# A change to a kernel

A Trainium2 kernel in raw Bass. Each change is traced through the code before it is run; then its result is given, and at the end why.

## The inputs

From the reference program:

~~~python
kernel_name = 'mk_conv_preact_d2_conv_nchw256_r2_2fc7af'
~~~

The reference program's inputs, by name, type and shape:

~~~text
x: float32 [4, 128, 48, 48]
L0_conv_w_offset: float32 [27, 128, 3, 3]
L0_conv_b_offset: float32 [27]
L0_conv_w_conv: float32 [128, 128, 3, 3]
L0_conv_b_conv: float32 [128]
L0_conv_gamma: float32 [128]
L0_conv_beta: float32 [128]
L1_conv_weight: float32 [128, 128, 3, 3]
L1_conv_bias: float32 [128]
~~~

## The kernel

This version passes the check below.

~~~python
import concourse.bass as bass
from concourse import mybir
from contextlib import ExitStack
F32 = mybir.dt.float32
I32 = mybir.dt.int32
ALU = mybir.AluOpType
ACT = mybir.ActivationFunctionType
P = 128
B, H, W = 4, 48, 48
HW = H * W
TAPS = 9
PW = W + 2
TILES = 3
CP = TILES * P
ROWS = CP // W
CHUNKS = HW // CP
ALL = B * CHUNKS
GROUP = 4
EPS = 1e-5
SIDE = H + 1
TABLE = SIDE * SIDE
ROUND = 12582912.0
NEWTON = 3
RSTEPS = 4 + 2 * NEWTON
LERPS = 3 * TILES
STEPS = 15
SHORT_STEPS = 12
BY_TILE = (0, ALL - 1)
TAP_SETS = ((0, 1, 2), (3, 4, 5), (6, 7, 8))
LAST_SETS = ((0, 1, 2), (3, 4, 5), (6, 7), (8,))
TILE_ROWS = 3
LERP = 3
LEAD = 4
PAUSE_EVERY, PAUSE_UNIT = 3, 1
SUMS, TURNS = 5, 3
IMAGES = 2
def copy_lag(c):
    return 1 if c in BY_TILE else 3
def conv_lag(c):
    return 1 if c in BY_TILE else 2
def conv_place(n, part):
    if n == 1:
        return 0, part
    return (n - 1, 0) if part == 2 else (n - 2, len(items(n - 2)) - 2 + part)
def turn_place(n):
    return (0, 3) if n == 1 else (n - 1, 1)
def index_place(n):
    return (0, 4) if n == 1 else (n - 1, 2)
def items(c):
    if c not in BY_TILE:
        return [[(k, t) for t in range(TILES)] for k in range(TAPS)]
    return [[(k, t) for k in taps] for t in range(TILES) for taps in (LAST_SETS if (c, t) == (ALL - 1, TILES - 1) else TAP_SETS)]
def first_item(c):
    return sum(len(items(i)) for i in range(c))
def pauses_to(c, i):
    n = first_item(c) + i + 1
    return n // PAUSE_EVERY if n % PAUSE_EVERY == 0 and n < first_item(ALL) - 1 else 0
def units_before(c, i):
    return c * TAPS * TILES + sum(len(units) for units in items(c)[:i])
def all_items():
    return [(c, i) for c in range(ALL) for i in range(len(items(c)))]
def last_use(c, unit):
    return next(i for i, units in enumerate(items(c)) if unit in units)
def part_count(c):
    return c + 2
def pos_step(part):
    return (SHORT_STEPS + (part - 1) * STEPS if part else 0) + 2
def landed(c, i):
    return 16 * sum(len(items(e)[i]) - (1 if pauses_to(e, i) else 0) for e in range(c + 1) if i < len(items(e)))
BANDS = 4
BR = H // BANDS
BP = BR * W
HB = BP // 2
HALF = W // 2
INV_EXTRA = (1, 3)
XN_PARTS = 3
X0 = (0, 1, 2, 4, CHUNKS)
BAND_ORDER = (1, 0, 3, 2)
MIX = 4
def build(nc, x_d, tab_d, woff_d, wconv_d, w1_d, boff_d, par_d, grid_d, out_d):
    with ExitStack() as ctx:
        def sb(name, shape, dt=F32):
            return ctx.enter_context(nc.sbuf_tensor(name, shape, dt))
        def ps(name):
            return ctx.enter_context(nc.psum_tensor(name, [P, 512], F32))
        def sem(name):
            return ctx.enter_context(nc.semaphore(name))
        x = sb("x", [P, B * HW])
        o = sb("o", [P, B * HW])
        xn = sb("xn", [P, IMAGES * PW, PW])
        g = sb("g", [P, TAPS, TILES, 4, P])
        mixed = g[:].rearrange("p k t q c -> p (k t q c)")[:, 0:MIX * PW * HALF].rearrange("p (m r w) -> p m r w", m=MIX, w=HALF)
        acc = sb("acc", [P, SUMS, TILES, P])
        cols = sb("cols", [P, TURNS, CP])
        woff = sb("woff", [P, TAPS, 27])
        wconv = sb("wconv", [P, TAPS, P])
        wcs = sb("wcs", [P, 2, TAPS, P])
        w1 = sb("w1", [P, TAPS, P])
        w1_rows = w1[:].rearrange("p (y x) c -> p y x c", x=3)
        w_mix = sb("w_mix", [P, 9, P])
        w_plus, w_minus, w_outer = (w_mix[:, i:i + 3, :] for i in (0, 3, 6))
        boff = sb("boff", [27, 1])
        params = sb("params", [P, 4])
        grid = sb("grid", [P, CHUNKS, TILES, 18])
        ident = sb("ident", [P, P])
        gavg = sb("gavg", [P, P])
        om = sb("om", [27, CP])
        mask = sb("mask", [P, TILES, 9])
        pos = sb("pos", [P, TILES, 18])
        low = sb("low", [P, TILES, 18])
        less_frac = sb("less_frac", [P, TILES, 18])
        rest = sb("rest", [P, TILES, 18])
        edge = sb("edge", [P, TILES, 18])
        inside = sb("inside", [P, TILES, 18])
        vm = sb("vm", [P, TILES, 9])
        vsum = sb("vsum", [P, TILES, 9])
        vt = sb("vt", [9, CP])
        ut = sb("ut", [9, 2, P])
        my = sb("my", [P, 2, TILES, 9])
        row = sb("row", [P, TILES, 9])
        idx = sb("idx", [P, 2, TILES, 9], I32)
        wt = sb("wt", [P, 2, 4, TILES, 9])
        bst = sb("bst", [P, 2 * BANDS, 6])
        mv = sb("mv", [P, 2])
        dev = sb("dev", [P, 2])
        gscale = sb("gscale", [P, 2 * B])
        gshift = sb("gshift", [P, 2 * B, 17])
        ost = sb("ost", [P, ALL, 6])
        last_stats = sb("last_stats", [P, 15])
        omv = sb("omv", [P, 2])
        wz = sb("wz", [P, TILES, 9])
        rq = sb("rq", [P, 4])
        eps = sb("eps", [P, 1])
        std = sb("std", [P, 2 * B + 1])
        bna = sb("bna", [P, 4])
        OMT = ps("OMT")
        VU = ps("VU")
        TP = (ps("TP0"), ps("TP1"))
        CO = (ps("CO0"), ps("CO1"))
        PA = (ps("PA0"), ps("PA1"))
        OM, OT, ST = OMT[0:27, 0:CP], OMT[:, CP:CP + 96], OMT[:, 500:502]
        VT, UT = VU[0:9, 0:CP], VU[0:9, CP:CP + P]
        MX = ((OMT, VU, *TP), (*CO, *PA))
        x0_in = [sem(f"x0{i}_in") for i in range(4)]
        xr_in = [sem(f"x{b}_in") for b in range(1, B)]
        wo_in = sem("wo_in")
        gr_in = sem("gr_in")
        wc_in = sem("wc_in")
        w1_in = sem("w1_in")
        consts = sem("consts")
        stats_in = sem("stats_in")
        dev_ready = sem("dev_ready")
        group_sums = sem("group_sums")
        gn_ready = sem("gn_ready")
        group_terms = sem("group_terms")
        xn_ready = sem("xn_ready")
        wcs_ready = sem("wcs_ready")
        u_summed = sem("u_summed")
        u_copied = sem("u_copied")
        om_ready = sem("om_ready")
        om_copied = sem("om_copied")
        om_turned = sem("om_turned")
        mask_ready = sem("mask_ready")
        idx_ready = sem("idx_ready")
        wt_ready = sem("wt_ready")
        v_ready = sem("v_ready")
        v_turned = sem("v_turned")
        v_copied = sem("v_copied")
        paused = sem("paused")
        gathered = [sem(f"gathered{i}") for i in range(max(len(items(c)) for c in range(ALL)))]
        scaled = sem("scaled")
        lerped = sem("lerped")
        turned = sem("turned")
        copied = sem("copied")
        conved = sem("conved")
        out_copied = sem("out_copied")
        index_step = sem("index_step")
        rsqrt_step = sem("rsqrt_step")
        bn_terms = sem("bn_terms")
        warm = sem("warm")
        std_ready = sem("std_ready")
        inv_ready = sem("inv_ready")
        bn_ready = sem("bn_ready")
        w_mixed = sem("w_mixed")
        relued = sem("relued")
        added = sem("added")
        summed = sem("summed")
        normed = sem("normed")
        mixed0 = sem("mixed0")
        mixed_ready = sem("mixed_ready")
        conv1 = sem("conv1")
        unmixed = sem("unmixed")
        finished = sem("finished")
        stored = sem("stored")
        block = ctx.enter_context(nc.Block())
        def interior(t, row, rows):
            return t[:, row:row + rows, 1:1 + W]
        def scale_of(n):
            return gscale[:, n:n + 1]
        def shift_of(n):
            return gshift[:, n, 8:9]
        def rows_of(t, start, n):
            return t[:, start:start + n].rearrange("p (r w) -> p r w", w=W)
        def co_bank(c, t):
            return CO[(c + t) % 2] if c == ALL - 1 and c in BY_TILE else CO[c % 2]
        def add_band(eng, b, j):
            s = b * HW + j * BP
            return eng.tensor_tensor(x[:, s:s + BP], x[:, s:s + BP], o[:, s:s + BP], ALU.add)
        def mix(eng, b, h, m):
            first, rows = (0, BR + 2) if h == 0 else (h * BR + 2, BR)
            src = xn[:, b % IMAGES * PW + first:b % IMAGES * PW + first + rows, :]
            d0, d2 = src[:, :, 0:W:2], src[:, :, 2:PW:2]
            d1, d3 = src[:, :, 1:W:2], src[:, :, 3:PW:2]
            p, q, op = ((d0, d2, ALU.subtract), (d1, d2, ALU.add), (d2, d1, ALU.subtract), (d1, d3, ALU.subtract))[m]
            return eng.tensor_tensor(mixed[:, m, first:first + rows, :], p, q, op)
        @block.sync
        def _(sp):
            for i in (0, 2):
                sp.dma_start(x[:, X0[i] * CP:X0[i + 1] * CP], x_d[:, 0, X0[i] * CP:X0[i + 1] * CP]).then_inc(x0_in[i], 16)
            sp.dma_start(woff[:], woff_d).then_inc(wo_in, 16)
            sp.dma_start(boff[:], boff_d).then_inc(wo_in, 16)
            sp.dma_start(grid[:], grid_d).then_inc(gr_in, 16)
            sp.dma_start(wconv[:], wconv_d).then_inc(wc_in, 16)
            sp.dma_start(params[:], par_d).then_inc(wc_in, 16)
            for b in range(1, B):
                if b > 1:
                    sp.wait_ge(xr_in[b - 2], 16)
                sp.dma_start(x[:, b * HW:(b + 1) * HW], x_d[:, b]).then_inc(xr_in[b - 1], 16)
            sp.dma_start(w1[:], w1_d).then_inc(w1_in, 16)
            for n in range(B * BANDS):
                sp.wait_ge(finished, 2 * n + 2)
                sp.dma_start(out_d[:, n * BP:(n + 1) * BP], x[:, n * BP:(n + 1) * BP]).then_inc(stored, 16)
            sp.wait_ge(stored, 16 * B * BANDS)
        @block.gpsimd
        def _(pl):
            xn4 = xn[:].rearrange("p (b r) w -> p b r w", b=IMAGES)
            pl.memset(wz[:], 0.0).then_inc(consts, 1)
            pl.memset(eps[:], EPS).then_inc(consts, 1)
            pl.memset(last_stats[:, 0:1], float(B * HW - 2 * P)).then_inc(consts, 1)
            pl.memset(gshift[:], 0.0).then_inc(consts, 1)
            pl.memset(gavg[:], 1.0 / GROUP).then_inc(consts, 1)
            pl.memset(ident[:], 0.0).then_inc(consts, 1)
            gv = gavg[:].rearrange("p (a b) -> p a b", b=GROUP)
            pl.wait_ge(consts, 5)
            pl.affine_select(out=gv, in_=gv, compare_op=ALU.is_ge, fill=0.0, base=0,
                             pattern=[[-GROUP, P // GROUP], [0, GROUP]], channel_multiplier=1).then_inc(consts, 1)
            pl.wait_ge(consts, 7)
            pl.affine_select(out=gv, in_=gv, compare_op=ALU.is_ge, fill=0.0, base=GROUP - 1,
                             pattern=[[GROUP, P // GROUP], [0, GROUP]], channel_multiplier=-1).then_inc(consts, 1)
            pl.affine_select(out=ident[:], in_=ident[:], compare_op=ALU.not_equal, fill=1.0, base=0,
                             pattern=[[-1, P]], channel_multiplier=1).then_inc(consts, 1)
            pl.memset(xn4[:, :, 0:PW:PW - 1, :], 0.0).then_inc(consts, 1)
            pl.memset(xn4[:, :, 1:1 + H, 0:PW:PW - 1], 0.0).then_inc(consts, 1)
            for c in range(ALL):
                pl.wait_ge(idx_ready, 1 if c == 0 else part_count(c))
                for i, units in enumerate(items(c)):
                    if c == 0 and i == len(TAP_SETS):
                        pl.wait_ge(idx_ready, 2)
                    if c:
                        used = max(last_use(c - 1, unit) for unit in units)
                        if i < len(items(c - 1)):
                            used = max(used, i)
                        pl.wait_ge(lerped, units_before(c - 1, used + 1) * LERP)
                    if first_item(c) + i >= LEAD:
                        pl.wait_ge(turned, first_item(c) + i - LEAD + 1)
                    for n, (k, t) in enumerate(units):
                        pl.indirect_dma_start(
                            out=g[:, k, t].rearrange("p q c -> p (q c)"), out_offset=None, in_=tab_d,
                            in_offset=bass.IndirectOffsetOnAxis(ap=idx[:, c % 2, t, k:k + 1], axis=0),
                        ).then_inc(paused if n == PAUSE_UNIT and pauses_to(c, i) else gathered[i], 16)
                    if pauses_to(c, i):
                        pl.wait_ge(paused, 16 * pauses_to(c, i))
            def add(b):
                for j in range(0, BANDS, 2):
                    pl.wait_ge(relued, b * BANDS + (BAND_ORDER.index(j) + 1))
                    add_band(pl, b, j).then_inc(added, 1)
            def mix_band(b, h):
                pl.wait_ge(normed, b * BANDS + (h + 1))
                if b:
                    pl.wait_ge(conv1, MIX * ((b - 1) * BANDS + min(h + 2, BANDS)))
                for m in range(MIX):
                    mix(pl, b, h, m).then_inc(mixed_ready, 1)
            add(0)
            for b in range(B - 1):
                mix_band(b, 1)
                mix_band(b, 2)
                add(b + 1)
                mix_band(b, 3)
                mix_band(b + 1, 0)
            for h in range(1, BANDS):
                mix_band(B - 1, h)
        @block.tensor
        def _(pe):
            def group_mean(n):
                pe.wait_ge(group_terms, 2 * n + 1)
                nc.tensor.matmul(ST[:, 0:1], gavg[:], mv[:, 0:1], start=True, stop=True).then_inc(group_sums, 1)
            def group_var(n):
                pe.wait_ge(group_terms, 2 * n + 2)
                nc.tensor.matmul(ST[:, 1:2], gavg[:], dev[:, 1:2], start=True, stop=True).then_inc(group_sums, 1)
            def shift_sums(b):
                pe.wait_ge(gn_ready, b + 1)
                for k in range(TAPS):
                    last = nc.tensor.matmul(UT, gshift[:, b, 8 - k:17 - k], wconv[:, k, :], start=(k == 0), stop=(k == TAPS - 1))
                last.then_inc(u_summed, 1)
            def warm_up(n):
                for _ in range(n):
                    nc.tensor.matmul(PA[0][:, 0:P], gavg[:], gavg[:], start=True, stop=True)
            def offset_conv(c, taps=range(TAPS), first=0, rows=ROWS):
                row = c // CHUNKS % IMAGES * PW + c % CHUNKS * ROWS + first
                for k in taps:
                    last = nc.tensor.matmul(OM[:, first * W:(first + rows) * W], woff[:, k, :],
                                            xn[:, row + k // 3:row + k // 3 + rows, k % 3:k % 3 + W],
                                            start=(k == 0), stop=(k == TAPS - 1))
                if taps[-1] == TAPS - 1:
                    last.then_inc(om_ready, 1)
            def turn_offsets(part, tiles=range(TILES)):
                pe.wait_ge(om_copied, part + 1)
                for t in tiles:
                    last = nc.tensor.transpose(OT[:, 32 * t:32 * t + 27], om[:, t * P:(t + 1) * P], ident[0:27, 0:27])
                last.then_inc(om_turned, 1)
            def turn_v(c):
                pe.wait_ge(v_ready, c + 1)
                for t in range(TILES):
                    last = nc.tensor.transpose(VT[:, t * P:(t + 1) * P], vsum[:, t, :], ident[:])
                last.then_inc(v_turned, 1)
            def conv_shift(c, t, lo, hi):
                if c == ALL - 1:
                    pe.wait_ge(out_copied, c + t - 1)
                elif c > 1:
                    pe.wait_ge(out_copied, c - 1)
                pe.wait_ge(u_copied, c // CHUNKS + 1)
                pe.wait_ge(v_copied, c + 1)
                nc.tensor.matmul(co_bank(c, t)[:, lo:hi], ut[:, c // CHUNKS % 2, :], vt[:, lo:hi], start=True, stop=False)
            def conv_item(c, i):
                units = items(c)[i]
                s = first_item(c) + i
                runs = [(k, t, P) for k, t in units] if c in BY_TILE else [(units[0][0], 0, CP)]
                if i == 0:
                    pe.wait_ge(wcs_ready, c // CHUNKS + 1)
                for n, (k, t, size) in enumerate(runs):
                    if k == 0:
                        conv_shift(c, t, t * P, t * P + size)
                    if n == 0:
                        pe.wait_ge(copied, s + 1)
                    last = nc.tensor.matmul(co_bank(c, t)[:, t * P:t * P + size], wcs[:, c // CHUNKS % 2, k, :], cols[:, s % TURNS, n * P:n * P + size],
                                            start=False, stop=(k == TAPS - 1))
                last.then_inc(conved, 1)
            def turn_item(c, i):
                units = items(c)[i]
                s = first_item(c) + i
                pe.wait_ge(lerped, units_before(c, i + 1) * LERP)
                if s > 1:
                    pe.wait_ge(copied, s - 1)
                for n in range(len(units)):
                    last = nc.tensor.transpose(TP[s % 2][:, n * P:(n + 1) * P], acc[:, s % SUMS, n, :], ident[:])
                last.then_inc(turned, 1)
            pe.wait_ge(consts, 8)
            warm_up(14)
            group_mean(0)
            warm_up(2)
            group_var(0)
            warm_up(7)
            pe.wait_ge(wo_in, 32)
            pe.wait_ge(xn_ready, 1)
            offset_conv(0, first=0, rows=TILE_ROWS)
            pe.wait_ge(consts, 9)
            turn_offsets(0, (0,))
            pe.wait_ge(mask_ready, 1)
            pe.wait_ge(xn_ready, 2)
            offset_conv(0, first=TILE_ROWS, rows=ROWS - TILE_ROWS)
            turn_offsets(1, (1, 2))
            pe.wait_ge(wc_in, 32)
            shift_sums(0)
            pe.wait_ge(u_copied, 1)
            turn_v(0)
            order = all_items()
            convs = 0
            for c in range(ALL):
                b, j = c // CHUNKS + 1, c % CHUNKS
                ahead = c + 1 < ALL
                prep = b < B
                for k in range(len(items(c))):
                    for n in range(c + 1, min(c + 3, ALL)):
                        for part in range(3):
                            if conv_place(n, part) != (c, k):
                                continue
                            if part == 0:
                                pe.wait_ge(wt_ready, part_count(n - 1))
                                pe.wait_ge(xn_ready, 2 * (n // CHUNKS) + XN_PARTS)
                            offset_conv(n, range(3 * part, 3 * part + 3))
                    turn_item(c, k)
                    while convs <= first_item(c) + k - conv_lag(c):
                        conv_item(*order[convs])
                        convs += 1
                    if ahead and turn_place(c + 1) == (c, k):
                        turn_offsets(part_count(c + 1) - 1)
                    if ahead and k == 6:
                        if prep and j >= 4:
                            pe.wait_ge(u_copied, b + 1)
                        turn_v(c + 1)
                    if prep and (j, k) == (2, 3):
                        pe.wait_ge(wt_ready, part_count(c + 1))
                        group_mean(b)
                    if prep and (j, k) == (2, 6):
                        group_var(b)
                    if prep and (j, k) == (4, 2):
                        pe.wait_ge(v_copied, c + 1)
                        shift_sums(b)
            for item in order[convs:]:
                conv_item(*item)
            warm_up(12)
            pe.wait_ge(relued, 1)
            warm_up(10)
            def layer1_band(n, h, stats=None):
                if n > 1:
                    pe.wait_ge(finished, 2 * (n - 1))
                for m in range(MIX):
                    if n == 0:
                        pe.wait_ge(mixed0, m + 1)
                    else:
                        pe.wait_ge(mixed_ready, MIX * (n - 1) + m + 1)
                    for ky in range(3):
                        w = (w1_rows[:, ky, 0], w_plus[:, ky], w_minus[:, ky], w1_rows[:, ky, 2])[m]
                        r = h * BR + ky
                        last = nc.tensor.matmul(MX[h % 2][m][:, 0:HB], w, mixed[:, m, r:r + BR, :], start=(ky == 0), stop=(ky == 2))
                    last.then_inc(conv1, 1)
                    if stats is not None and m == 0:
                        group_mean(stats)
                    if stats is not None and m == 2:
                        group_var(stats)
            pe.wait_ge(w_mixed, 4)
            group_mean(B)
            group_var(B)
            for b in range(B):
                for h in range(BANDS):
                    layer1_band(b * BANDS + h, h, b + B + 1 if h == 2 and b + 1 < B else None)
        @block.scalar
        def _(act):
            def norm_xn(b, part):
                first, last = (((0, TILE_ROWS + 1), (TILE_ROWS + 1, ROWS + 1), (ROWS + 1, H)) if b == 0 else ((0, ROWS + 1), (ROWS + 1, H)))[part]
                act.wait_ge(gn_ready, b + 1)
                nc.scalar.activation(interior(xn, b % IMAGES * PW + 1 + first, last - first), rows_of(x, b * HW + first * W, (last - first) * W),
                                     ACT.Identity, scale=scale_of(b), bias=shift_of(b)).then_inc(xn_ready, 1)
            def scale_weights(b):
                act.wait_ge(gn_ready, b + 1)
                act.wait_ge(wc_in, 32)
                if b > 1:
                    act.wait_ge(conved, first_item((b - 1) * CHUNKS))
                nc.scalar.activation(wcs[:, b % 2].rearrange("p k c -> p (k c)"), wconv[:].rearrange("p k c -> p (k c)"),
                                     ACT.Copy, scale=scale_of(b)).then_inc(wcs_ready, 1)
            def copy_u(b):
                act.wait_ge(u_summed, b + 1)
                nc.scalar.activation(ut[:, b % 2, :], UT, ACT.Copy).then_inc(u_copied, 1)
            def copy_offsets(part, lo=0, hi=CP):
                act.wait_ge(om_ready, part + 1)
                nc.scalar.activation(om[:, lo:hi], OM[:, lo:hi], ACT.Identity, bias=boff[:]).then_inc(om_copied, 1)
            def masks(part, lo=0, hi=TILES):
                act.wait_ge(om_turned, part + 1)
                act.wait_ge(index_step, pos_step(part))
                nc.scalar.activation(mask[:, lo:hi], OT.rearrange("p (t n) -> p t n", n=32)[:, lo:hi, 18:27], ACT.Sigmoid).then_inc(mask_ready, 1)
            def deviation_of(n):
                act.wait_ge(group_sums, 2 * n + 2)
                nc.scalar.activation(std[:, n:n + 1], ST[:, 1:2], ACT.Sqrt, bias=eps[:]).then_inc(std_ready, 1)
            def copy_v(c):
                act.wait_ge(v_turned, c + 1)
                if c:
                    act.wait_ge(conved, first_item(c - 1) + (1 if c - 1 not in BY_TILE else (TILES - 1) * len(TAP_SETS) + 1))
                nc.scalar.activation(vt[:], VT, ACT.Copy).then_inc(v_copied, 1)
            def copy_cols(c, i):
                size = len(items(c)[i]) * P
                s = first_item(c) + i
                act.wait_ge(turned, s + 1)
                if s >= TURNS:
                    act.wait_ge(conved, s - TURNS + 1)
                nc.scalar.activation(cols[:, s % TURNS, 0:size], TP[s % 2][:, 0:size], ACT.Copy).then_inc(copied, 1)
            def copy_out_tile(t):
                lo, hi = t * P, (t + 1) * P
                act.wait_ge(conved, first_item(ALL) if t == TILES - 1 else first_item(ALL - 1) + (t + 1) * len(TAP_SETS))
                nc.scalar.activation(o[:, (ALL - 1) * CP + lo:(ALL - 1) * CP + hi], co_bank(ALL - 1, t)[:, lo:hi],
                                     ACT.Identity, bias=params[:, 0:1]).then_inc(out_copied, 1)
            def copy_out(c):
                act.wait_ge(conved, first_item(c + 1))
                nc.scalar.activation(o[:, c * CP:(c + 1) * CP], CO[c % 2][:, 0:CP], ACT.Identity, bias=params[:, 0:1]).then_inc(out_copied, 1)
            def scale_item(c, i):
                s = first_item(c) + i
                act.wait_ge(gathered[i], landed(c, i))
                if pauses_to(c, i):
                    act.wait_ge(paused, 16 * pauses_to(c, i))
                if s > 1:
                    act.wait_ge(lerped, (units_before(c, i - 1) if i else units_before(c - 1, len(items(c - 1)) - 1)) * LERP)
                for n, (k, t) in enumerate(items(c)[i]):
                    nc.scalar.activation(PA[s % 2][:, n * P:(n + 1) * P], g[:, k, t, 0, :], ACT.Copy,
                                         scale=wt[:, c % 2, 0, t, k:k + 1]).then_inc(scaled, 1)
            for i in (1, 3):
                act.dma_start(x[:, X0[i] * CP:X0[i + 1] * CP], x_d[:, 0, X0[i] * CP:X0[i + 1] * CP]).then_inc(x0_in[i], 16)
            act.wait_ge(consts, 2)
            nc.scalar.activation(mask[:, 0, 0:1], wz[:, 0, 0:1], ACT.Sqrt, bias=eps[:])
            deviation_of(0)
            act.wait_ge(consts, 11)
            norm_xn(0, 0)
            nc.scalar.activation(mask[:, 2], wz[:, 2], ACT.Sigmoid).then_inc(warm, 1)
            norm_xn(0, 1)
            act.wait_ge(wo_in, 32)
            copy_offsets(0, 0, TILE_ROWS * W)
            masks(0, 0, 1)
            norm_xn(0, 2)
            copy_offsets(1, TILE_ROWS * W, CP)
            masks(1, 1, TILES)
            copy_u(0)
            act.wait_ge(wt_ready, 1)
            scale_item(0, 0)
            scale_weights(0)
            copy_v(0)
            order = all_items()
            copies = 0
            for c in range(ALL):
                b, j = c // CHUNKS + 1, c % CHUNKS
                ahead = c + 1 < ALL
                prep = b < B
                act.wait_ge(wt_ready, part_count(c))
                for k in range(1 if c == 0 else 0, len(items(c))):
                    scale_item(c, k)
                    while copies <= first_item(c) + k - copy_lag(c):
                        copy_cols(*order[copies])
                        copies += 1
                    if c and k == (1 if c in BY_TILE else 5):
                        copy_out(c - 1)
                    if c == ALL - 1 and k == 3:
                        nc.scalar.activation(rq[:, 0:1], eps[:], ACT.Sqrt, bias=eps[:]).then_inc(warm, 1)
                    if c == ALL - 1 and k in (4, 7):
                        copy_out_tile(k // len(TAP_SETS) - 1)
                    if ahead and turn_place(c + 1) == (c, k):
                        copy_offsets(part_count(c + 1) - 1)
                    if ahead and index_place(c + 1) == (c, k):
                        masks(part_count(c + 1) - 1)
                    if ahead and k == 7:
                        copy_v(c + 1)
                    if prep and (j, k) == (3, 7):
                        norm_xn(b, 0)
                    if prep and (j, k) == (4, 0):
                        norm_xn(b, 1)
                    if prep and (j, k) == (4, 2):
                        scale_weights(b)
                    if prep and (j, k) == (4, 5):
                        copy_u(b)
            for item in order[copies:]:
                copy_cols(*item)
            copy_out_tile(TILES - 1)
            def relu(b):
                for j in BAND_ORDER:
                    ob = o[:, b * HW + j * BP:b * HW + (j + 1) * BP]
                    nc.scalar.activation(ob, ob, ACT.Relu, scale=bna[:, 0:1], bias=bna[:, 1:2]).then_inc(relued, 1)
            def normalise(b):
                act.wait_ge(gn_ready, b + B + 1)
                for h in range(BANDS):
                    first, last = (h * BR + 1 if h else 0), min((h + 1) * BR + 1, H)
                    if b >= IMAGES:
                        if b > IMAGES or h:
                            act.wait_ge(mixed_ready, MIX * ((b - IMAGES) * BANDS + h))
                        else:
                            act.wait_ge(mixed0, MIX)
                    nc.scalar.activation(interior(xn, b % IMAGES * PW + first + 1, last - first), rows_of(x, b * HW + first * W, (last - first) * W),
                                         ACT.Identity, scale=scale_of(b + B), bias=shift_of(b + B)).then_inc(normed, 1)
            act.wait_ge(bn_terms, ALL + 6)
            nc.scalar.activation(std[:, 2 * B:], omv[:, 1:2], ACT.Sqrt, bias=eps[:]).then_inc(std_ready, 1)
            act.wait_ge(bn_ready, 2)
            for b in range(B):
                relu(b)
                deviation_of(b + B)
                normalise(b)
        @block.vector
        def _(dve):
            def rsqrt(n, out, var):
                done = [0]
                def step(ins):
                    done[0] += 1
                    ins.then_inc(rsqrt_step, 1)
                    dve.wait_ge(rsqrt_step, n * RSTEPS + done[0])
                v, y, t, nv = (rq[:, i:i + 1] for i in range(4))
                nc.vector.tensor_scalar(nv, var, EPS, -0.5, ALU.add, ALU.mult).then_inc(rsqrt_step, 1)
                done[0] += 1
                step(nc.vector.tensor_scalar(v, var, EPS, None, ALU.add))
                step(nc.vector.tensor_scalar(t.bitcast(I32), v.bitcast(I32), 1, None, ALU.arith_shift_right))
                step(nc.vector.tensor_scalar(y.bitcast(I32), t.bitcast(I32), -1.0, float(0x5F3759DF), ALU.mult, ALU.add))
                for i in range(NEWTON):
                    step(nc.vector.tensor_scalar(t, y, y, nv, ALU.mult, ALU.mult))
                    step(nc.vector.scalar_tensor_tensor(out if i == NEWTON - 1 else y, t, 1.5, y, ALU.add, ALU.mult))
            stats_done = [0]
            def aggregate(slots):
                dve.wait_ge(stats_in, stats_done[0])
                nc.vector.bn_aggr(mv[:], bst[:, 0:slots].rearrange("p a b -> p (a b)")).then_inc(group_terms, 1)
            def deviation(n):
                dve.wait_ge(group_sums, 2 * n + 1)
                dve.wait_ge(group_terms, 2 * n + 1)
                nc.vector.tensor_tensor(dev[:, 0:1], mv[:, 0:1], ST[:, 0:1], ALU.subtract).then_inc(dev_ready, 1)
                dve.wait_ge(dev_ready, n + 1)
                nc.vector.scalar_tensor_tensor(dev[:, 1:2], dev[:, 0:1], dev[:, 0:1], mv[:, 1:2], ALU.mult, ALU.add).then_inc(group_terms, 1)
            stds = [0]
            def inverse_std(n, out):
                stds[0] += 1
                dve.wait_ge(std_ready, stds[0])
                nc.vector.reciprocal(out, std[:, n:n + 1]).then_inc(inv_ready, 1)
                dve.wait_ge(inv_ready, stds[0] + INV_EXTRA[stds[0] > 1])
            def group_scale_std(n):
                inverse_std(n, scale_of(n))
                nc.vector.scalar_tensor_tensor(shift_of(n), ST[:, 0:1], -1.0, scale_of(n), ALU.mult, ALU.mult).then_inc(gn_ready, 1)
            def group_scale(n, nr):
                dve.wait_ge(group_sums, 2 * n + 2)
                rsqrt(nr, scale_of(n), ST[:, 1:2])
                nc.vector.scalar_tensor_tensor(shift_of(n), ST[:, 0:1], -1.0, scale_of(n), ALU.mult, ALU.mult).then_inc(gn_ready, 1)
            def statistics(b):
                for j in range(CHUNKS):
                    if b == 0 and j in X0:
                        dve.wait_ge(x0_in[X0.index(j)], 16)
                    nc.vector.bn_stats(bst[:, j, :], x[:, b * HW + j * CP:b * HW + (j + 1) * CP]).then_inc(stats_in, 1)
                stats_done[0] += CHUNKS
                aggregate(CHUNKS)
            steps = [0]
            def indices(c, part, lo=0, hi=TILES):
                def step(ins):
                    steps[0] += 1
                    ins.then_inc(index_step, 1)
                    dve.wait_ge(index_step, steps[0])
                assert steps[0] + 2 == pos_step(part)
                s = steps[0]
                b, j = divmod(c, CHUNKS)
                ot = OT.rearrange("p (t n) -> p t n", n=32)
                n = slice(lo, hi)
                mv_y, mv_x = less_frac[:, n, 0:9], less_frac[:, n, 9:18]
                dve.wait_ge(om_turned, part + 1)
                nc.vector.scalar_tensor_tensor(low[:, n], ot[:, n, 0:18], -0.5, grid[:, j, n], ALU.add, ALU.add).then_inc(index_step, 1)
                nc.vector.scalar_tensor_tensor(pos[:, n], grid[:, j, n], -ROUND, ot[:, n, 0:18], ALU.add, ALU.add).then_inc(index_step, 1)
                dve.wait_ge(index_step, s + 1)
                nc.vector.tensor_scalar(low[:, n], low[:, n], ROUND - 1.0, ROUND + H - 1.0, ALU.max, ALU.min).then_inc(index_step, 1)
                dve.wait_ge(index_step, s + 2)
                nc.vector.tensor_scalar(pos[:, n], pos[:, n], -1.0, float(H), ALU.max, ALU.min).then_inc(index_step, 1)
                dve.wait_ge(index_step, s + 3)
                nc.vector.tensor_scalar(row[:, n], low[:, n, 0:9], -ROUND, float(SIDE), ALU.add, ALU.mult).then_inc(index_step, 1)
                dve.wait_ge(index_step, s + 5)
                nc.vector.scalar_tensor_tensor(idx[:, c % 2, n], low[:, n, 9:18], float(b * TABLE + SIDE + 1) - ROUND, row[:, n], ALU.add, ALU.add).then_inc(idx_ready, 1)
                nc.vector.scalar_tensor_tensor(less_frac[:, n], low[:, n], -ROUND, pos[:, n], ALU.add, ALU.subtract).then_inc(index_step, 1)
                steps[0] = s + 6
                dve.wait_ge(index_step, s + 6)
                step(nc.vector.tensor_scalar(rest[:, n], less_frac[:, n], 1.0, None, ALU.add))
                dve.wait_ge(mask_ready, part + 1)
                nc.vector.tensor_tensor(my[:, 0, n], mask[:, n], rest[:, n, 0:9], ALU.mult).then_inc(index_step, 1)
                steps[0] += 1
                step(nc.vector.scalar_tensor_tensor(my[:, 1, n], mask[:, n], -1.0, mv_y, ALU.mult, ALU.mult))
                for q in range(4):
                    if q % 2:
                        last = nc.vector.scalar_tensor_tensor(wt[:, c % 2, q, n], my[:, q // 2, n], -1.0, mv_x, ALU.mult, ALU.mult)
                    else:
                        last = nc.vector.tensor_tensor(wt[:, c % 2, q, n], my[:, q // 2, n], rest[:, n, 9:18], ALU.mult)
                    if q < 3:
                        last.then_inc(index_step, 1)
                        steps[0] += 1
                last.then_inc(wt_ready, 1)
                if hi < TILES:
                    return
                step(nc.vector.tensor_scalar(edge[:], pos[:], -1.0, float(H), ALU.mult, ALU.add))
                step(nc.vector.scalar_tensor_tensor(inside[:], pos[:], 1.0, edge[:], ALU.add, ALU.min))
                step(nc.vector.scalar_tensor_tensor(vm[:], inside[:, :, 0:9], 1.0, mask[:], ALU.min, ALU.mult))
                if c:
                    dve.wait_ge(v_turned, c)
                nc.vector.scalar_tensor_tensor(vsum[:], inside[:, :, 9:18], 1.0, vm[:], ALU.min, ALU.mult).then_inc(v_ready, 1)
            def tile_statistics(t):
                dve.wait_ge(out_copied, ALL + t)
                out = last_stats[:, 3 + 6 * (t - 1):9 + 6 * (t - 1)] if t else ost[:, ALL - 1, :]
                lo = (ALL - 1) * CP + t * P
                nc.vector.bn_stats(out, o[:, lo:lo + P]).then_inc(bn_terms, 1)
            def out_statistics(c):
                dve.wait_ge(out_copied, c + 1)
                nc.vector.bn_stats(ost[:, c, :], o[:, c * CP:(c + 1) * CP]).then_inc(bn_terms, 1)
            def lerp_item(c, i):
                units = items(c)[i]
                s = first_item(c) + i
                done = units_before(c, i)
                dve.wait_ge(gathered[i], landed(c, i))
                if pauses_to(c, i):
                    dve.wait_ge(paused, 16 * pauses_to(c, i))
                dve.wait_ge(scaled, done + len(units))
                for q in range(1, 4):
                    for n, (k, t) in enumerate(units):
                        if q > 1:
                            dve.wait_ge(lerped, done * LERP + (q - 2) * len(units) + n + 1)
                        if q == 3 and n == 0 and s >= SUMS:
                            dve.wait_ge(turned, s - SUMS + 1)
                        a = PA[s % 2][:, n * P:(n + 1) * P]
                        nc.vector.scalar_tensor_tensor(acc[:, s % SUMS, n, :] if q == 3 else a, g[:, k, t, q, :],
                                                       wt[:, c % 2, q, t, k:k + 1], a, ALU.mult, ALU.add).then_inc(lerped, 1)
            statistics(0)
            deviation(0)
            y, t, nv = (rq[:, i:i + 1] for i in range(1, 4))
            dve.wait_ge(group_sums, 2)
            dve.wait_ge(std_ready, 1)
            nc.vector.tensor_scalar(nv, ST[:, 1:2], EPS, -0.5, ALU.add, ALU.mult).then_inc(inv_ready, 1)
            inverse_std(0, y)
            nc.vector.tensor_scalar(t, y, y, nv, ALU.mult, ALU.mult).then_inc(inv_ready, 1)
            dve.wait_ge(inv_ready, 3)
            nc.vector.scalar_tensor_tensor(scale_of(0), t, 1.5, y, ALU.add, ALU.mult).then_inc(inv_ready, 1)
            dve.wait_ge(inv_ready, 4)
            nc.vector.scalar_tensor_tensor(shift_of(0), ST[:, 0:1], -1.0, scale_of(0), ALU.mult, ALU.mult).then_inc(gn_ready, 1)
            dve.wait_ge(gr_in, 16)
            dve.wait_ge(warm, 1)
            indices(0, 0, 0, 1)
            indices(0, 1, 1, TILES)
            for c in range(ALL):
                b, j = c // CHUNKS + 1, c % CHUNKS
                prep = b < B
                for k in range(len(items(c))):
                    lerp_item(c, k)
                    if c and k == (2 if c in BY_TILE else 7):
                        out_statistics(c - 1)
                    if c == ALL - 1 and k == 4:
                        tile_statistics(0)
                    if c == ALL - 1 and k == 5:
                        dve.wait_ge(bn_terms, ALL)
                        nc.vector.bn_aggr(omv[:], ost[:].rearrange("p a b -> p (a b)")).then_inc(bn_terms, 1)
                    if c == ALL - 1 and k == 6:
                        dve.wait_ge(bn_terms, ALL + 1)
                        nc.vector.tensor_scalar(last_stats[:, 1:2], omv[:, 0:1], 1.0, None, ALU.mult).then_inc(bn_terms, 1)
                        nc.vector.tensor_scalar(last_stats[:, 2:3], omv[:, 1:2], float(B * HW - 2 * P), None, ALU.mult).then_inc(bn_terms, 1)
                    if c == ALL - 1 and k == 7:
                        tile_statistics(1)
                    if c + 1 < ALL and index_place(c + 1) == (c, k):
                        indices(c + 1, part_count(c + 1) - 1)
                    if prep and (j, k) == (1, 5):
                        dve.wait_ge(xr_in[b - 1], 16)
                        statistics(b)
                    if prep and (j, k) == (2, 5):
                        deviation(b)
                    if prep and (j, k) == (3, 5):
                        group_scale(b, b - 1)
                    if c == ALL - 2 and k == 6:
                        dve.wait_ge(w1_in, 16)
                        nc.vector.tensor_scalar(w_outer, w1_rows[:, :, 0], 0.5, None, ALU.mult).then_inc(w_mixed, 1)
                        dve.wait_ge(w_mixed, 1)
                        nc.vector.scalar_tensor_tensor(w_outer, w1_rows[:, :, 2], 0.5, w_outer, ALU.mult, ALU.add).then_inc(w_mixed, 1)
                        dve.wait_ge(w_mixed, 2)
                        nc.vector.scalar_tensor_tensor(w_plus, w1_rows[:, :, 1], 0.5, w_outer, ALU.mult, ALU.add).then_inc(w_mixed, 1)
                        nc.vector.scalar_tensor_tensor(w_minus, w1_rows[:, :, 1], -0.5, w_outer, ALU.mult, ALU.add).then_inc(w_mixed, 1)
            tile_statistics(TILES - 1)
            dve.wait_ge(bn_terms, ALL + 4 + 1)
            dve.wait_ge(wc_in, 32)
            nc.vector.bn_aggr(omv[:], last_stats[:]).then_inc(bn_terms, 1)
            inverse_std(2 * B, bna[:, 2:3])
            nc.vector.scalar_tensor_tensor(bna[:, 3:4], bna[:, 2:3], -1.0, params[:, 1:2], ALU.mult, ALU.mult).then_inc(bn_terms, 1)
            nc.vector.tensor_tensor(bna[:, 0:1], bna[:, 2:3], params[:, 1:2], ALU.mult).then_inc(bn_ready, 1)
            dve.wait_ge(bn_terms, ALL + 7)
            nc.vector.scalar_tensor_tensor(bna[:, 1:2], omv[:, 0:1], bna[:, 3:4], params[:, 2:3], ALU.mult, ALU.add).then_inc(bn_ready, 1)
            def sums(b):
                def pieces(j):
                    for i in range(2):
                        s = b * HW + j * BP + i * HB
                        nc.vector.bn_stats(bst[:, 2 * j + i, :], x[:, s:s + HB]).then_inc(stats_in, 1)
                for j in range(1, BANDS, 2):
                    dve.wait_ge(relued, b * BANDS + (BAND_ORDER.index(j) + 1))
                    add_band(nc.vector, b, j).then_inc(summed, 1)
                    dve.wait_ge(summed, b * (BANDS // 2) + (j // 2 + 1))
                    pieces(j)
                for j in range(0, BANDS, 2):
                    dve.wait_ge(added, b * (BANDS // 2) + (j // 2 + 1))
                    pieces(j)
                stats_done[0] += 2 * BANDS
                aggregate(2 * BANDS)
            def finish(n, h):
                pairs = x[:, n * BP:(n + 1) * BP].rearrange("p (i two) -> p i two", two=2)
                even, odd = pairs[:, :, 0], pairs[:, :, 1]
                m0, m1, m2, m3 = (t[:, 0:HB] for t in MX[h % 2])
                s = n * 4
                dve.wait_ge(conv1, MIX * n + 2)
                nc.vector.scalar_tensor_tensor(even, m1, params[:, 3:4], even, ALU.add, ALU.add).then_inc(unmixed, 1)
                nc.vector.scalar_tensor_tensor(odd, m1, params[:, 3:4], odd, ALU.add, ALU.add).then_inc(unmixed, 1)
                dve.wait_ge(unmixed, s + 1)
                nc.vector.tensor_tensor(even, even, m0, ALU.add).then_inc(unmixed, 1)
                dve.wait_ge(conv1, MIX * n + 3)
                dve.wait_ge(unmixed, s + 2)
                nc.vector.tensor_tensor(odd, odd, m2, ALU.subtract).then_inc(unmixed, 1)
                dve.wait_ge(unmixed, s + 3)
                nc.vector.tensor_tensor(even, even, m2, ALU.add).then_inc(finished, 1)
                dve.wait_ge(conv1, MIX * n + 4)
                dve.wait_ge(unmixed, s + 4)
                nc.vector.tensor_tensor(odd, odd, m3, ALU.subtract).then_inc(finished, 1)
            sums(0)
            deviation(B)
            group_scale_std(B)
            dve.wait_ge(normed, 1)
            for m in range(MIX):
                mix(nc.vector, 0, 0, m).then_inc(mixed0, 1)
            for b in range(B - 1):
                finish(b * BANDS, 0)
                sums(b + 1)
                finish(b * BANDS + 1, 1)
                deviation(b + B + 1)
                group_scale_std(b + B + 1)
                finish(b * BANDS + 2, 2)
                finish(b * BANDS + 3, 3)
            for h in range(BANDS):
                finish((B - 1) * BANDS + h, h)
def kernel(x, L0_conv_w_offset, L0_conv_b_offset, L0_conv_w_conv, L0_conv_b_conv, L0_conv_gamma, L0_conv_beta,
           L1_conv_weight, L1_conv_bias):
    import numpy as np
    import concourse.bacc as bacc
    from concourse.bass_utils import run_bass_kernel_spmd as run
    def taps_first(w):
        return np.ascontiguousarray(np.transpose(w, (1, 2, 3, 0))).reshape(P, TAPS, w.shape[0])
    order = [2 * k for k in range(9)] + [2 * k + 1 for k in range(9)] + list(range(18, 27))
    n = np.arange(HW).reshape(CHUNKS * TILES, P).T
    k = np.arange(TAPS)
    gy = (n // W)[:, :, None] + (k // 3 - 1)[None, None, :]
    gx = (n % W)[:, :, None] + (k % 3 - 1)[None, None, :]
    grid = (np.concatenate([gy, gx], axis=2) + ROUND).astype(np.float32).reshape(P, CHUNKS, TILES, 18)
    tokens = np.pad(np.transpose(np.asarray(x), (0, 2, 3, 1)), ((0, 0), (1, 1), (1, 1), (0, 0)))
    corners = [tokens[:, y:y + SIDE, z:z + SIDE] for y in range(2) for z in range(2)]
    arrays = {
        "x_dram": np.ascontiguousarray(np.transpose(np.asarray(x), (1, 0, 2, 3))).reshape(P, B, HW),
        "corner_table": np.ascontiguousarray(np.stack(corners, axis=3)).reshape(B * TABLE, 4 * P),
        "woff_dram": taps_first(np.asarray(L0_conv_w_offset)[order]),
        "wconv_dram": taps_first(np.asarray(L0_conv_w_conv)),
        "w1_dram": taps_first(np.asarray(L1_conv_weight)),
        "boff_dram": np.ascontiguousarray(np.asarray(L0_conv_b_offset)[order]).reshape(27, 1),
        "par_dram": np.ascontiguousarray(np.stack([np.asarray(v) for v in (
            L0_conv_b_conv, L0_conv_gamma, L0_conv_beta, L1_conv_bias)], axis=1)),
        "grid_dram": grid,
    }
    nc = bacc.Bacc("TRN2", target_bir_lowering=False, num_devices=1)
    aps = [nc.dram_tensor(name, a.shape, F32, kind="ExternalInput").ap() for name, a in arrays.items()]
    out = nc.dram_tensor("out_dram", (P, B * HW), F32, kind="ExternalOutput").ap()
    build(nc, *aps, out)
    r = run(nc, [arrays], core_ids=[0])
    y = r.results[0]["out_dram"].reshape(P, B, H, W)
    return np.ascontiguousarray(np.transpose(y, (1, 0, 2, 3)))
~~~

## The check

Each version is built for the chip and then run in the instruction-level simulator with its race detector on. The run must end, and the outputs must be finite and agree with the reference within bounds. A version can fail by a data race, a semaphore race, a deadlock, NaN or inf, wrong values, a read of memory that it has not written, or a refusal by the build. The simulator fills memory that was never written with NaN and refuses most reads of bytes that still belong to an earlier tile.

## Change 1, to the kernel above

~~~diff
--- before.py
+++ after.py
@@ -38,10 +38,18 @@
     return 1 if c in BY_TILE else 3
 def conv_lag(c):
     return 1 if c in BY_TILE else 2
-def conv_place(n, part):
-    if n == 1:
-        return 0, part
-    return (n - 1, 0) if part == 2 else (n - 2, len(items(n - 2)) - 2 + part)
+SPREAD = {3: (0,), 4: (1,), 5: (2,), 6: (3,), 7: (4, 5), 8: (6, 7)}
+FIRST_SPREAD = {5: (0, 1), 6: (2, 3), 7: (4, 5), 8: (6, 7)}
+LAST_TAPS = (8,)
+def offset_taps(c, i):
+    if c == 0 and i < 3:
+        return 1, tuple(range(3 * i, 3 * i + 3))
+    if i == 0 and c + 1 < ALL:
+        return c + 1, LAST_TAPS
+    spread = SPREAD if c else FIRST_SPREAD
+    if c + 2 < ALL and i in spread:
+        return c + 2, spread[i]
+    return None, ()
 def turn_place(n):
     return (0, 3) if n == 1 else (n - 1, 1)
 def index_place(n):
@@ -138,7 +146,7 @@
         TP = (ps("TP0"), ps("TP1"))
         CO = (ps("CO0"), ps("CO1"))
         PA = (ps("PA0"), ps("PA1"))
-        OM, OT, ST = OMT[0:27, 0:CP], OMT[:, CP:CP + 96], OMT[:, 500:502]
+        OM, OT = OMT[0:27, 0:CP], OMT[:, CP:CP + 96]
         VT, UT = VU[0:9, 0:CP], VU[0:9, CP:CP + P]
         MX = ((OMT, VU, *TP), (*CO, *PA))
         x0_in = [sem(f"x0{i}_in") for i in range(4)]
@@ -195,6 +203,8 @@
         block = ctx.enter_context(nc.Block())
         def interior(t, row, rows):
             return t[:, row:row + rows, 1:1 + W]
+        def group_stats(n):
+            return (VU if n < B else OMT)[:, 500:502]
         def scale_of(n):
             return gscale[:, n:n + 1]
         def shift_of(n):
@@ -293,10 +303,10 @@
         def _(pe):
             def group_mean(n):
                 pe.wait_ge(group_terms, 2 * n + 1)
-                nc.tensor.matmul(ST[:, 0:1], gavg[:], mv[:, 0:1], start=True, stop=True).then_inc(group_sums, 1)
+                nc.tensor.matmul(group_stats(n)[:, 0:1], gavg[:], mv[:, 0:1], start=True, stop=True).then_inc(group_sums, 1)
             def group_var(n):
                 pe.wait_ge(group_terms, 2 * n + 2)
-                nc.tensor.matmul(ST[:, 1:2], gavg[:], dev[:, 1:2], start=True, stop=True).then_inc(group_sums, 1)
+                nc.tensor.matmul(group_stats(n)[:, 1:2], gavg[:], dev[:, 1:2], start=True, stop=True).then_inc(group_sums, 1)
             def shift_sums(b):
                 pe.wait_ge(gn_ready, b + 1)
                 for k in range(TAPS):
@@ -380,14 +390,12 @@
                 ahead = c + 1 < ALL
                 prep = b < B
                 for k in range(len(items(c))):
-                    for n in range(c + 1, min(c + 3, ALL)):
-                        for part in range(3):
-                            if conv_place(n, part) != (c, k):
-                                continue
-                            if part == 0:
-                                pe.wait_ge(wt_ready, part_count(n - 1))
-                                pe.wait_ge(xn_ready, 2 * (n // CHUNKS) + XN_PARTS)
-                            offset_conv(n, range(3 * part, 3 * part + 3))
+                    n, taps = offset_taps(c, k)
+                    if taps and taps[0] == 0:
+                        pe.wait_ge(wt_ready, part_count(n - 1))
+                        pe.wait_ge(xn_ready, 2 * (n // CHUNKS) + XN_PARTS)
+                    if taps:
+                        offset_conv(n, taps)
                     turn_item(c, k)
                     while convs <= first_item(c) + k - conv_lag(c):
                         conv_item(*order[convs])
@@ -399,7 +407,6 @@
                             pe.wait_ge(u_copied, b + 1)
                         turn_v(c + 1)
                     if prep and (j, k) == (2, 3):
-                        pe.wait_ge(wt_ready, part_count(c + 1))
                         group_mean(b)
                     if prep and (j, k) == (2, 6):
                         group_var(b)
@@ -460,7 +467,7 @@
                 nc.scalar.activation(mask[:, lo:hi], OT.rearrange("p (t n) -> p t n", n=32)[:, lo:hi, 18:27], ACT.Sigmoid).then_inc(mask_ready, 1)
             def deviation_of(n):
                 act.wait_ge(group_sums, 2 * n + 2)
-                nc.scalar.activation(std[:, n:n + 1], ST[:, 1:2], ACT.Sqrt, bias=eps[:]).then_inc(std_ready, 1)
+                nc.scalar.activation(std[:, n:n + 1], group_stats(n)[:, 1:2], ACT.Sqrt, bias=eps[:]).then_inc(std_ready, 1)
             def copy_v(c):
                 act.wait_ge(v_turned, c + 1)
                 if c:
@@ -592,7 +599,7 @@
             def deviation(n):
                 dve.wait_ge(group_sums, 2 * n + 1)
                 dve.wait_ge(group_terms, 2 * n + 1)
-                nc.vector.tensor_tensor(dev[:, 0:1], mv[:, 0:1], ST[:, 0:1], ALU.subtract).then_inc(dev_ready, 1)
+                nc.vector.tensor_tensor(dev[:, 0:1], mv[:, 0:1], group_stats(n)[:, 0:1], ALU.subtract).then_inc(dev_ready, 1)
                 dve.wait_ge(dev_ready, n + 1)
                 nc.vector.scalar_tensor_tensor(dev[:, 1:2], dev[:, 0:1], dev[:, 0:1], mv[:, 1:2], ALU.mult, ALU.add).then_inc(group_terms, 1)
             stds = [0]
@@ -603,11 +610,11 @@
                 dve.wait_ge(inv_ready, stds[0] + INV_EXTRA[stds[0] > 1])
             def group_scale_std(n):
                 inverse_std(n, scale_of(n))
-                nc.vector.scalar_tensor_tensor(shift_of(n), ST[:, 0:1], -1.0, scale_of(n), ALU.mult, ALU.mult).then_inc(gn_ready, 1)
+                nc.vector.scalar_tensor_tensor(shift_of(n), group_stats(n)[:, 0:1], -1.0, scale_of(n), ALU.mult, ALU.mult).then_inc(gn_ready, 1)
             def group_scale(n, nr):
                 dve.wait_ge(group_sums, 2 * n + 2)
-                rsqrt(nr, scale_of(n), ST[:, 1:2])
-                nc.vector.scalar_tensor_tensor(shift_of(n), ST[:, 0:1], -1.0, scale_of(n), ALU.mult, ALU.mult).then_inc(gn_ready, 1)
+                rsqrt(nr, scale_of(n), group_stats(n)[:, 1:2])
+                nc.vector.scalar_tensor_tensor(shift_of(n), group_stats(n)[:, 0:1], -1.0, scale_of(n), ALU.mult, ALU.mult).then_inc(gn_ready, 1)
             def statistics(b):
                 for j in range(CHUNKS):
                     if b == 0 and j in X0:
@@ -693,13 +700,13 @@
             y, t, nv = (rq[:, i:i + 1] for i in range(1, 4))
             dve.wait_ge(group_sums, 2)
             dve.wait_ge(std_ready, 1)
-            nc.vector.tensor_scalar(nv, ST[:, 1:2], EPS, -0.5, ALU.add, ALU.mult).then_inc(inv_ready, 1)
+            nc.vector.tensor_scalar(nv, group_stats(0)[:, 1:2], EPS, -0.5, ALU.add, ALU.mult).then_inc(inv_ready, 1)
             inverse_std(0, y)
             nc.vector.tensor_scalar(t, y, y, nv, ALU.mult, ALU.mult).then_inc(inv_ready, 1)
             dve.wait_ge(inv_ready, 3)
             nc.vector.scalar_tensor_tensor(scale_of(0), t, 1.5, y, ALU.add, ALU.mult).then_inc(inv_ready, 1)
             dve.wait_ge(inv_ready, 4)
-            nc.vector.scalar_tensor_tensor(shift_of(0), ST[:, 0:1], -1.0, scale_of(0), ALU.mult, ALU.mult).then_inc(gn_ready, 1)
+            nc.vector.scalar_tensor_tensor(shift_of(0), group_stats(0)[:, 0:1], -1.0, scale_of(0), ALU.mult, ALU.mult).then_inc(gn_ready, 1)
             dve.wait_ge(gr_in, 16)
             dve.wait_ge(warm, 1)
             indices(0, 0, 0, 1)
~~~

### Trace

1. The hunks in order.
 - Hunk 1 replaces `conv_place` by `SPREAD`, `FIRST_SPREAD`, `LAST_TAPS` and `offset_taps`. It sets when the PE writes OM (bank OMT, columns 0:384).
 - Hunk 2 drops `ST` = OMT[:, 500:502].
 - Hunk 3 adds `group_stats(n)`: VU[:, 500:502] for n < 4, else OMT[:, 500:502].
 - Hunk 4 points `group_mean` and `group_var` at it.
 - Hunk 5 rewrites the PE loop, one `offset_taps` call per item.
 - Hunk 6 removes `pe.wait_ge(wt_ready, part_count(c + 1))` before `group_mean(b)`.
 - Hunks 7 to 10 move the ACT and DVE readers (`deviation_of`, `deviation`, `group_scale_std`, `group_scale`, the opening sequence) to `group_stats`.

2. Tap coverage. CHUNKS = 2304/384 = 6 and ALL = 24.
 - Chunk 1: (0,0), (0,1), (0,2) give taps 0-2, 3-5, 6-8.
 - Chunk 2: (0,5) to (0,8) give 0-1, 2-3, 4-5, 6-7, then (1,0) gives 8.
 - Chunk 10, a middle one: (8,3) to (8,6) give 0, 1, 2, 3; (8,7) gives 4-5; (8,8) gives 6-7; (9,0) gives 8.
 - Chunk 23: starts at (21,3), ends at (22,0).
 - At c = 22 and 23 `c + 2 < ALL` is false, so no chunk 24 arises. Every chunk gets nine taps and one `om_ready`.

3. Does another write clear `has_written` in OMT while a group is open? The Trainium skill's PSUM page says a start matmul clears the whole 2 KiB bank on the quadrants written. `turn_offsets` for c+1 sits at (c,1), after tap 8 at (c,0) and before tap 0 at (c,3). For c = 0 it sits at (0,3), between chunk 1's end at k = 2 and chunk 2's start at k = 5. The statistics for n < 4 no longer write OMT, and n >= 4 come after chunk 23. No open sum is cut.

4. Is the first OMT write ordered after that bank's readers? At (c,3) the PE waits `wt_ready` >= part_count(c+1) = c+3. This is raised in `indices(c+1)` on DVE (c,2), which waits `mask_ready`; the ACT mask read follows `copy_offsets`. All OM and OT readers have finished, and `wt_ready` closes it.

5. Can that wait hang? `indices(c+1)` needs `om_turned` from PE (c,1), and masks from ACT (c,2). ACT (c,2) copies columns up to item first_item(c)-1, whose `turned` and `conved` come from earlier PE trips. At c = 0, PE (0,5) needs DVE (0,4), which needs PE (0,3) and ACT (0,4); the latter's last `copy_cols` needs `turned` 4, from PE (0,3). For an image boundary, chunk 6 starts at (4,3) and waits `xn_ready` >= 5; ACT gives the two parts at (3,7) and (4,0). There is no cycle.

6. Do bytes overlap in VU? UT is columns 384:512 on partitions 0-8, so it shares columns 500 and 501 with the statistics. Statistics for image b are written at (2,3) and (2,6), and last read by DVE `group_scale` at (3,5). `shift_sums(b)` at (4,2) waits `gn_ready` b+1. `copy_u(b)` at (4,5) is awaited through `u_copied` before `turn_v` at (4,6), before the next statistics. At the start, `shift_sums(0)` waits `gn_ready` 1, and the ACT read at `deviation_of(0)` precedes `xn_ready`. The bytes are kept apart in time.

7. VU bank accesses around `group_mean(b)` at (2,3), say c = 2. The last ACT read is `copy_v(2)`, issued at (1,7). PE `conv_item(2,0)` runs at (2,2) (lag 2), and its `conv_shift` waits `v_copied` >= 3. So the ACT read is over, and the removed `wt_ready` wait is not needed for VU.

8. DVE `deviation(b)` at (2,5) reads VU column 500. PE `turn_v(3)` at (2,6) writes VU. `turn_item(2,6)` first waits `lerped` of item 6, which DVE issues after waiting `dev_ready`. That closes this pair. The (3,5) reads against `turn_v` at (3,6) close the same way.

9. Next is the second statistic. At PE (2,6) the order is `turn_v(c + 1)`, whose last transpose raises `v_turned` to c+2 = 4, then `group_var(b)`, which waits `group_terms` 2b+2 and writes VU[:, 501] on 128 partitions. ACT at (2,7) runs `copy_v(3)`, `nc.scalar.activation(vt[:], VT, ACT.Copy)`, reading VU[0:9, 0:384]. Does anything order the two?

10. ACT's waits at (2,7) up to that read: `scale_item(2,7)` needs gathers of item 7 and `lerped` through item (2,5); `copy_cols` goes to item first_item(2)+4, needing `turned` from PE (2,4) and `conved` first_item(2)+2; `copy_v(3)` needs `v_turned` 4 and `conved` first_item(2)+1. None of them needs `group_var` or a later PE instruction. The gather of item 7 needs `turned` only through item 3. So nothing makes ACT wait for `group_sums`.

11. In the other direction, `group_var` waits only `group_terms`, raised by DVE at (2,5). The PE does not wait `v_copied` 4 until `conv_shift` of chunk 3. So the PE write and the ACT read are unordered in both directions, both enabled right after the same transpose.

12. The bytes are disjoint (column 501 against 0:384), but bank VU and quadrant 0 are shared. The Trainium skill's PSUM page says a TensorE write and a ScalarE read in the same bank and quadrant collide even at disjoint columns, and raise an error. The kernel elsewhere orders disjoint columns of a bank: `shift_sums` at (4,2) waits `v_copied` and `turn_v` waits `u_copied`. Before the edit `group_var` wrote OMT, which `copy_v` never reads, so this pair is new. It recurs at c = 2, 8 and 14.

13. The forecast: tap order, accumulation and the OMT waits should hold, and values would be right if no collision struck. The standing fault is `group_var(b)` against `copy_v(c + 1)` in bank VU, first at c = 2. A data race by bank conflict is expected; the doubt is whether the detector flags it when the short matmul may finish before ACT starts reading.

Verdict before the run: it fails with a data race (chance of passing: 21 in 100).

### Result

The version failed with a data race.

~~~text
PsumBankConflict: PSUM bank conflict (core 0): Activation READ(VU) and the earlier PE WRITE(VU) both use PSUM bank 1, partitions 0-31, and nothing orders them: the earlier instruction is PE instruction #230 and engine Activation is only synchronized with PE instructions through #229.
Prior Instruction I-3025 :  PE Matmult wait:S[group_terms]>=4 out=[dt.float32@VU_set+501:[[512, 128], [1, 1]]] in=[dt.float32@dev_set+1:[[2, 128], [1, 1]], dt.float32@gavg_set:[[128, 128], [1, 128]]] start_tensor_calc=True stop_tensor_calc=True tile_size=(128, 128) tile_position=(0, 0)  update:S[group_sums]++1
Current Instruction I-5499 : ACT Activation wait:S[conved]>=19 out=[dt.float32@vt_set:[[384, 9], [1, 384]]] in=[dt.float32@VU_set:[[512, 9], [1, 384]], 0, 1, 0] func=ActivationFunctionType.Copy  update:S[v_copied]++1
~~~

## Trying a fix

Steps 9 to 12 found this: PE #230 is `group_var(1)`, waiting `group_terms` 4 and writing VU+501; ACT is `copy_v(3)`, waiting `conved` 19 = first_item(2)+1. #229 is `turn_v(3)`'s last transpose. Issuing `group_var` before `turn_v` lets `v_turned` cover both PE writes.

~~~diff
--- before.py
+++ after.py
@@ -403,12 +403,12 @@
                     if ahead and turn_place(c + 1) == (c, k):
                         turn_offsets(part_count(c + 1) - 1)
+                    if prep and (j, k) == (2, 3):
+                        group_mean(b)
+                    if prep and (j, k) == (2, 6):
+                        group_var(b)
                     if ahead and k == 6:
                         if prep and j >= 4:
                             pe.wait_ge(u_copied, b + 1)
                         turn_v(c + 1)
-                    if prep and (j, k) == (2, 3):
-                        group_mean(b)
-                    if prep and (j, k) == (2, 6):
-                        group_var(b)
                     if prep and (j, k) == (4, 2):
                         pe.wait_ge(v_copied, c + 1)
~~~

`copy_v(c + 1)` waits for a transpose issued after `group_var(b)`. The earlier `copy_v(c)` is already awaited by `conv_shift`, and `deviation(b)` precedes the `lerped` count that `turn_item(c, 6)` awaits, so the moved wait adds no cycle. Semaphore counts stay the same. At c = 2, 8 and 14 the same order holds. The remaining risk is another VU or OMT bank pair hidden by this first stop; the recounted pairs are ordered. Chance of passing: 90 in 100.

The patched version passed the check.

The run confirms that `group_var(b)` ahead of `turn_v(c + 1)` passes the check; the patched version was not run on a chip. The patch cures the fault by order alone and keeps the whole change. Moving `group_mean(b)` as well alters nothing, because it runs at k = 3 and `turn_v` runs in the loop only at k = 6. The transposes now follow one small matmul, whose `group_terms` wait is already met through `turn_item(c, 6)`. A wait for `v_copied` at c + 2 before `group_var(b)` would also order the pair, but would hold the PE for the ACT copy.

## Why change 1 failed

The deciding rule is on the PSUM page of the Trainium skill and in the message: different engines on one bank and quadrant must be ordered, whatever the columns. Before the change `group_var` wrote `OMT`, which `copy_v` never reads, so its place behind `turn_v` did no harm.

A run on the chip can go wrong: the page says overlapping accesses raise `PSUM_COLLISION` without arbitration and readers mostly get wrong data. Whether these two short accesses would overlap in time is not run.

The trace in hindsight. Steps 9 to 12 decided it and hold: the message names exactly the pair they describe. In step 2, "one `om_ready`" leaves out chunk 0, which raises it twice, in code the edit does not touch. The doubt in step 13, that the detector might miss the pair because the short matmul could finish first, is settled: the checker judges the missing order, not the overlap. The passing run of the patched version also finds no fault in the tap spread and OMT waits of steps 2 to 5, under the simulator only.

To carry over. When a small PSUM result is moved into another bank, list every access by another engine, read or write, to that bank in the quadrants that the result's writer and readers touch. Check for each such pair that waits order one access after the other, in either direction. Disjoint columns do not help.
